# First full raw-Bass version of the fused layernorm, channel-softmax attention, shared feed-forward and top-2 routed expert block

A Trainium2 kernel in raw Bass, reviewed for correctness before it was run.

## The reference

~~~python
import numpy as np
import jax
import jax.numpy as jnp
def _softmax(x, axis=-1):
    return jax.nn.softmax(x, axis=axis)
def _gelu(x):
    return jax.nn.gelu(x, approximate=True)
def _silu(x):
    return jax.nn.silu(x)
def _sigmoid(x):
    return jax.nn.sigmoid(x)
def _layernorm(x, axis=-1, eps=1e-05):
    m = jnp.mean(x, axis=axis, keepdims=True)
    v = jnp.var(x, axis=axis, keepdims=True)
    return (x - m) / jnp.sqrt(v + eps)
def _scatter_add(tgt, idx, src, axis=0):
    return tgt.at[idx].add(src)
def _segment_sum(src, seg, n):
    return jax.ops.segment_sum(src, seg, n)
kernel_name = 'mk_prb_d1_jaxref_r8_3d9be5'
def setup_inputs(seed: int=0):
    np.random.seed(seed)
    _w = jnp.asarray
    def _L0_attn_setup():
        import jax, jax.numpy as jnp
        import numpy as np
        HEADS = 16
        key = jax.random.key(seed)
        k1, k2, k3, k4 = jax.random.split(key, 4)
        C, T, E = (8, 512, 128)
        D = E // HEADS
        x = jax.random.normal(k1, (C, T, E), dtype=jnp.float32)
        Wq = jax.random.normal(k2, (D, D), dtype=jnp.float32) * (1.0 / np.sqrt(D))
        Wk = jax.random.normal(k3, (D, D), dtype=jnp.float32) * (1.0 / np.sqrt(D))
        Wv = jax.random.normal(k4, (D, D), dtype=jnp.float32) * (1.0 / np.sqrt(D))
        return {'x': x, 'Wq': Wq, 'Wk': Wk, 'Wv': Wv}
    _L0_attn_in = _L0_attn_setup()
    def _L0_ffn_setup():
        import jax, jax.numpy as jnp
        import numpy as np
        DIM = 128
        INTER = 176
        N_EXPERTS = 16
        TOPK = 2
        N_SHARED = 2
        SHARED_INTER = N_SHARED * INTER
        ROUTE_SCALE = 1.0
        key = jax.random.key(seed)
        ks = jax.random.split(key, 16)
        s = 0.02
        return {'x': jax.random.normal(ks[0], (2, 256, DIM), dtype=jnp.float32), 'gate_w': jax.random.normal(ks[1], (DIM, N_EXPERTS), dtype=jnp.float32) * s, 'gate_b': jnp.zeros((N_EXPERTS,), dtype=jnp.float32), 'w1': jax.random.normal(ks[2], (N_EXPERTS, DIM, INTER), dtype=jnp.float32) * s, 'b1': jnp.zeros((N_EXPERTS, INTER), dtype=jnp.float32), 'w3': jax.random.normal(ks[3], (N_EXPERTS, DIM, INTER), dtype=jnp.float32) * s, 'b3': jnp.zeros((N_EXPERTS, INTER), dtype=jnp.float32), 'w2': jax.random.normal(ks[4], (N_EXPERTS, INTER, DIM), dtype=jnp.float32) * s, 'b2': jnp.zeros((N_EXPERTS, DIM), dtype=jnp.float32), 'sw1': jax.random.normal(ks[5], (DIM, SHARED_INTER), dtype=jnp.float32) * s, 'sb1': jax.random.normal(ks[6], (SHARED_INTER,), dtype=jnp.float32) * s, 'sw3': jax.random.normal(ks[7], (DIM, SHARED_INTER), dtype=jnp.float32) * s, 'sb3': jax.random.normal(ks[8], (SHARED_INTER,), dtype=jnp.float32) * s, 'sw2': jax.random.normal(ks[9], (SHARED_INTER, DIM), dtype=jnp.float32) * s, 'sb2': jax.random.normal(ks[10], (DIM,), dtype=jnp.float32) * s}
    _L0_ffn_in = _L0_ffn_setup()
    _d = {'L0_attn_x': _L0_attn_in['x'], 'L0_attn_Wq': _L0_attn_in['Wq'], 'L0_attn_Wk': _L0_attn_in['Wk'], 'L0_attn_Wv': _L0_attn_in['Wv'], 'L0_ffn_gate_w': _L0_ffn_in['gate_w'], 'L0_ffn_gate_b': _L0_ffn_in['gate_b'], 'L0_ffn_w1': _L0_ffn_in['w1'], 'L0_ffn_b1': _L0_ffn_in['b1'], 'L0_ffn_w3': _L0_ffn_in['w3'], 'L0_ffn_b3': _L0_ffn_in['b3'], 'L0_ffn_w2': _L0_ffn_in['w2'], 'L0_ffn_b2': _L0_ffn_in['b2'], 'L0_ffn_sw1': _L0_ffn_in['sw1'], 'L0_ffn_sb1': _L0_ffn_in['sb1'], 'L0_ffn_sw3': _L0_ffn_in['sw3'], 'L0_ffn_sb3': _L0_ffn_in['sb3'], 'L0_ffn_sw2': _L0_ffn_in['sw2'], 'L0_ffn_sb2': _L0_ffn_in['sb2']}
    _x0 = _d['L0_attn_x']
    _d['L0_attn_x'] = jax.random.normal(jax.random.fold_in(jax.random.key(seed), 1), (16, 256, 128), dtype=_x0.dtype)
    del _x0
    return _d
def reference(L0_attn_x, L0_attn_Wq, L0_attn_Wk, L0_attn_Wv, L0_ffn_gate_w, L0_ffn_gate_b, L0_ffn_w1, L0_ffn_b1, L0_ffn_w3, L0_ffn_b3, L0_ffn_w2, L0_ffn_b2, L0_ffn_sw1, L0_ffn_sb1, L0_ffn_sw3, L0_ffn_sb3, L0_ffn_sw2, L0_ffn_sb2):
    def _L0_attn_ref(x, Wq, Wk, Wv):
        import jax, jax.numpy as jnp
        import numpy as np
        HEADS = 16
        C, T, E = x.shape
        H = HEADS
        D = E // H
        xr = x.reshape(C, T, H, D)
        q = jnp.einsum('cthd,ed->cthe', xr, Wq)
        k = jnp.einsum('cthd,ed->cthe', xr, Wk)
        v = jnp.einsum('cthd,ed->cthe', xr, Wv)
        diag_scores = jnp.einsum('cthd,cthd->cth', q, k) / jnp.sqrt(jnp.asarray(E, x.dtype))
        probs = jax.nn.softmax(diag_scores, axis=0)
        vsum = v.sum(axis=1)
        attn = probs[..., None] * vsum[:, None, :, :]
        return attn.reshape(C, T, E)
    def _L0_ffn_ref(x, gate_w, gate_b, w1, b1, w3, b3, w2, b2, sw1, sb1, sw3, sb3, sw2, sb2):
        import jax, jax.numpy as jnp
        import numpy as np
        DIM = 128
        INTER = 176
        N_EXPERTS = 16
        TOPK = 2
        N_SHARED = 2
        SHARED_INTER = N_SHARED * INTER
        ROUTE_SCALE = 1.0
        shape = x.shape
        xf = x.reshape(-1, DIM)
        logits = xf @ gate_w + gate_b
        scores = jax.nn.softmax(logits.astype(jnp.float32), axis=-1)
        top_vals, top_idx = jax.lax.top_k(scores, TOPK)
        weights = (top_vals * ROUTE_SCALE).astype(x.dtype)
        cw = (jax.nn.one_hot(top_idx, N_EXPERTS, dtype=x.dtype) * weights[..., None]).sum(axis=1)
        h = jnp.einsum('td,edh->teh', xf, w1) + b1
        g = jnp.einsum('td,edh->teh', xf, w3) + b3
        a = jax.nn.silu(h) * g
        y = jnp.einsum('teh,ehd,te->td', a, w2, cw) + cw @ b2
        z = jax.nn.silu(xf @ sw1 + sb1) * (xf @ sw3 + sb3) @ sw2 + sb2
        return (y + z).reshape(shape)
    x = L0_attn_x
    xn = _layernorm(x, axis=-1)
    x = x + _L0_attn_ref(xn, L0_attn_Wq, L0_attn_Wk, L0_attn_Wv) + _L0_ffn_ref(xn, L0_ffn_gate_w, L0_ffn_gate_b, L0_ffn_w1, L0_ffn_b1, L0_ffn_w3, L0_ffn_b3, L0_ffn_w2, L0_ffn_b2, L0_ffn_sw1, L0_ffn_sb1, L0_ffn_sw3, L0_ffn_sb3, L0_ffn_sw2, L0_ffn_sb2)
    return x
_drawn_inputs = setup_inputs
def setup_inputs(seed=0):
    import zlib
    import numpy as np
    out = dict(_drawn_inputs(seed))
    spreads = {'L0_ffn_gate_b': (0.0, 0.8),
     'L0_ffn_b1': (0.0, 0.8),
     'L0_ffn_b3': (0.0, 0.8),
     'L0_ffn_b2': (0.0, 0.8)}
    factors = {'L0_ffn_gate_w': 7.468,
     'L0_ffn_w1': 8.0,
     'L0_ffn_w3': 8.0,
     'L0_ffn_w2': 8.0,
     'L0_ffn_sw1': 8.0,
     'L0_ffn_sb1': 8.0,
     'L0_ffn_sw3': 8.0,
     'L0_ffn_sb3': 8.0,
     'L0_ffn_sw2': 8.0,
     'L0_ffn_sb2': 18.143}
    for name, (base, spread) in spreads.items():
        noise = np.random.default_rng([zlib.crc32(name.encode()), seed]).standard_normal(out[name].shape)
        drawn = base * np.exp(spread * noise) if base else spread * noise
        out[name] = jnp.asarray(drawn.astype(out[name].dtype))
    for name, factor in factors.items():
        out[name] = (out[name] * factor).astype(out[name].dtype)
    return out
~~~

## The kernel

A first version; none has passed the check yet.

The kernel computes the whole layer in one launch, with one instruction stream per engine and hand-placed semaphores. It normalises and transposes tokens, forms attention scores from a block-diagonal Wq^T Wk, and ranks the tokens of the top-2 experts with triangular-matrix counts. It scatters token rows into 80 expert-sorted slots of 128 rows and runs the shared network while that routing settles. The 80 expert tiles then pass through a five-engine software pipeline whose steady state is a rolled loop with peeled ends. Weighted rows are scattered back to DRAM and summed with the residual.

~~~python
import concourse.bass as bass
from concourse import mybir
from contextlib import ExitStack
ALU = mybir.AluOpType
ACT = mybir.ActivationFunctionType
AX = mybir.AxisListType
F32 = mybir.dt.float32
BF16 = mybir.dt.bfloat16
I32 = mybir.dt.int32
U32 = mybir.dt.uint32
P = 128
C, T = 16, 256
N = C * T
NT = N // P
GT = 4
NG = NT // GT
GW = GT * P
H, D = 16, 8
NE, F = 16, 176
FH = F // 2
F2 = 2 * F
SF = 352
SCH = [(0, 128), (128, 128), (256, 96)]
NB = len(SCH)
NS = 80
UN = 8
ROW = P + 2
EPS = 1e-5
BIG = 3.0e38
NBIAS = NE * (F2 + P)
K_ID, K_BLK, K_U, K_ONE = 0, 128, 256, 384
K_BO = 512
K_REV = K_BO + H
K_TILE = K_REV + NE
K_TOK = K_TILE + NS
K_PAD = K_TOK + NT
K_EPS = K_PAD + NS
KW = K_EPS + 2
NY = 2 * N + NS * P
class Chain:
    def __init__(self, eng, sem):
        self.eng, self.sem, self.base, self.n = eng, sem, 0, 0
    def did(self, ins):
        ins.then_inc(self.sem, 1)
        self.n += 1
    def sync(self, ins=None):
        if ins is not None:
            self.did(ins)
        self.eng.wait_ge(self.sem, self.base + self.n)
    def turn(self, start, it, per):
        self.base, self.n = start + it * per, 0
    def after(self, total):
        self.base, self.n = 0, total
def build(nc, d):
    ctx = ExitStack()
    with ctx:
        def sb(name, shape, dt=F32):
            return ctx.enter_context(nc.sbuf_tensor(name, shape, dt))
        def sem(name):
            return ctx.enter_context(nc.semaphore(name))
        xslot = nc.dram_tensor("xslot", (NS * P, ROW), F32).ap()
        ydram = nc.dram_tensor("ydram", (NY, P), F32).ap()
        bdram = nc.dram_tensor("bdram", (3, NBIAS), BF16).ap()
        kc = sb("kc", [P, KW])
        ubf = sb("ubf", [P, P], BF16)
        obf = sb("obf", [P, P], BF16)
        X = sb("X", [P, NT, P])
        XR = sb("XR", [P, NT, ROW])
        xnT = sb("xnT", [P, N])
        xns = sb("xns", [P, 2, GT, P])
        xTs = sb("xTs", [P, 2, GW])
        prod = sb("prod", [P, 2, GW])
        st = sb("st", [P, NT, 6])
        mv = sb("mv", [P, NT, 2])
        rstd = sb("rstd", [P, NT])
        xsum = sb("xsum", [P, C])
        wqk = sb("wqk", [P, 3, P])
        wbd = sb("wbd", [P, 3, P])
        mbd = sb("mbd", [P, P])
        gw = sb("gw", [P, NE])
        gb = sb("gb", [P, NE])
        sb2 = sb("sb2", [P, P])
        sw1 = sb("sw1", [P, SF])
        sw3 = sb("sw3", [P, SF])
        sw2 = sb("sw2", [P, NB, P])
        sbc = sb("sbc", [P, NB, 2])
        fw = sb("fw", [P, NS * ROW])
        fill = fw[:, :].rearrange("p (s r) -> p s r", r=ROW)
        w13 = fw[:, 0:NE * F2]
        w2 = fw[0:FH, NE * F2:NE * (F2 + 2 * P)]
        braw = sb("braw", [P, NBIAS // P])
        bres = sb("bres", [P, NBIAS // P])
        bprt = sb("bprt", [P, 3, NBIAS // P], BF16)
        bsp = sb("bsp", [3, NBIAS], BF16)
        Vb = sb("Vb", [P, C, P])
        lg = sb("lg", [P, NT, NE])
        ex = sb("ex", [P, NT, NE])
        sd = sb("sd", [P, C, 2 * H])
        pr = sb("pr", [P, C, 2 * H])
        at = sb("at", [P, 2, 2, P])
        eq = sb("eq", [P, NT, NE])
        lg2 = sb("lg2", [P, NT, NE])
        m1 = sb("m1", [P, NT, NE])
        m2 = sb("m2", [P, NT, NE])
        mbf = sb("mbf", [P, NT, NE], BF16)
        tj = sb("tj", [P, NE, NT])
        gj = sb("gj", [P, NE, NT])
        one = sb("one", [P, NE * NT])
        slot = sb("slot", [P, NT, NE])
        sm = sb("sm", [P, 8, NT])
        se = sb("se", [P, 8, NE])
        ntl = sb("ntl", [P, NE], I32)
        idx = sb("idx", [P, 2, NT], I32)
        ecmp = sb("ecmp", [1, NS, NE])
        emf = sb("emf", [1, NS])
        emi = sb("emi", [1, NS], I32)
        sS = sb("sS", [P, 2, NB, GW])
        sG = sb("sG", [P, 2, NB, GW])
        Qv = sG[:].rearrange("p b c w -> p (b c w)")[:, 0:C * P].rearrange("p (c e) -> p c e", c=C)
        yl = sS[:].rearrange("p b c w -> p (b c w)")[:, 0:4 * GW].rearrange("p (b k w) -> p b k w", b=2, k=2)
        ob = sS[:].rearrange("p b c w -> p (b c w)")[:, 4 * GW:6 * GW].rearrange("p (b w) -> p b w", b=2)
        RX = sb("RX", [P, UN, ROW])
        meta = sb("meta", [P, UN, 2])
        xTs_w = xTs[:].rearrange("p b w -> p (b w)")
        rxT = xTs_w[:, 0:2 * P].rearrange("p (b w) -> p b w", b=2)
        sg = xTs_w[:, 2 * P:2 * P + 2 * F].rearrange("p (b w) -> p b w", b=2)
        ra = xTs_w[:, 2 * P + 2 * F:2 * P + 4 * F].rearrange("p (b w) -> p b w", b=2)
        raT = sb("raT", [FH, 2, 2 * P])
        yb = sb("yb", [P, UN, P])
        PS = ctx.enter_context(nc.psum_tensor("PS", [P, 8, 512], F32))
        MX, MX2, R1, R2, SUM, CW1, CW2 = range(7)
        NEX, TLF, PIN, BAS, OFF = range(5)
        ident = kc[:, K_ID:K_ID + P]
        rev_b = kc[:, K_REV:K_REV + NE].rearrange("p (a e) -> p a e", a=1).to_broadcast([P, NT, NE])
        def over_e(col):
            return col.rearrange("p (t a) -> p t a", a=1).to_broadcast([P, NT, NE])
        l_x = [sem(f"l_x{g}") for g in range(NG)]
        x_in = sem("x_in")
        l_kc, l_ws, l_sh, l_w13, l_w2, l_b = (sem(n) for n in ("l_kc", "l_ws", "l_sh", "l_w13", "l_w2", "l_b"))
        cd, ca, cp = sem("cd"), sem("ca"), sem("cp")
        k_bf, k_wbd, k_mbd, k_bprt = sem("k_bf"), sem("k_wbd"), sem("k_mbd"), sem("k_bprt")
        d_bst, d_bld, d_fill = sem("d_bst"), sem("d_bld"), sem("d_fill")
        s_var, s_std, s_xn, s_xr, s_tp, s_xt, s_xc = (sem(n) for n in ("s_var", "s_std", "s_xn", "s_xr", "s_tp", "s_xt", "s_xc"))
        s_y, s_pr, s_sc = sem("s_y"), sem("s_pr"), sem("s_sc")
        s_lg, s_dl, s_ds, s_exg, s_exa, s_q, s_v, s_vb = (sem(n) for n in ("s_lg", "s_dl", "s_ds", "s_exg", "s_exa", "s_q", "s_v", "s_vb"))
        s_m, s_rk, s_em, s_idx, s_cw = (sem(n) for n in ("s_m", "s_rk", "s_em", "s_idx", "s_cw"))
        s_up, s_sg, s_sm, s_z, s_za = (sem(n) for n in ("s_up", "s_sg", "s_sm", "s_z", "s_za"))
        s_at, s_ax, s_x2 = sem("s_at"), sem("s_ax"), sem("s_x2")
        d_sc = [sem("d_sc0"), sem("d_sc1")]
        d_rx = [sem(f"d_rx{u}") for u in range(UN)]
        d_y = [sem(f"d_y{u}") for u in range(UN)]
        r_meta, r_tp, r_xt, r_up, r_sg, r_a, r_at, r_att, r_dn, r_y = (
            sem(n) for n in ("r_meta", "r_tp", "r_xt", "r_up", "r_sg", "r_a", "r_at", "r_att", "r_dn", "r_y"))
        d_yl = [sem("d_yl0"), sem("d_yl1")]
        d_o = [sem("d_o0"), sem("d_o1")]
        s_f1, s_f2 = sem("s_f1"), sem("s_f2")
        x_v = d["x"].rearrange("(t p) e -> p t e", p=P)
        out_v = d["out"].rearrange("(t p) e -> p t e", p=P)
        y_v = ydram[0:2 * N, :].rearrange("(k t p) e -> k p t e", k=2, p=P)
        xs_v = xslot.rearrange("(s p) r -> s p r", p=P)
        def j_turn(j, u, ahead):
            return loop_it[0] + (u + ahead) // UN
        loop_it = [None]
        def steps(eng, run, chain=None, per=0):
            turns = (NS - 4) // UN
            for j in (-1, 0, 1):
                run(j, j, True)
            start = chain.n if chain else 0
            with eng.Fori(0, turns) as it:
                loop_it[0] = it
                if chain:
                    chain.turn(start, it, per)
                for u in range(2, 2 + UN):
                    run(it * UN + u, u, False)
            if chain:
                chain.after(start + turns * per)
            for j in range(2 + turns * UN, NS + 4):
                run(j, j, True)
        def has(j, fixed):
            return not fixed or 0 <= j < NS
        block = ctx.enter_context(nc.Block())
        @block.sync
        def _(sp):
            sp.dma_start(kc[:], d["kc"]).then_inc(l_kc, 16)
            for g in range(NG):
                sp.dma_start(X[:, g * GT:(g + 1) * GT, :], x_v[:, g * GT:(g + 1) * GT, :]).then_inc(l_x[g], 16)
                if g == 0:
                    sp.dma_start(wqk[:].rearrange("p a b -> p (a b)"), d["wqk"]).then_inc(l_ws, 16)
                    sp.dma_start(gw[:], d["gate_w"]).then_inc(l_ws, 16)
                    sp.dma_start(gb[:], d["gate_b"].to_broadcast([P, NE])).then_inc(l_ws, 16)
                    sp.dma_start(sb2[:], d["sb2"].to_broadcast([P, P])).then_inc(l_ws, 16)
                    sp.dma_start(braw[:], d["biases"]).then_inc(l_b, 16)
            sp.dma_start(sw1[:], d["sw1"]).then_inc(l_sh, 16)
            sp.dma_start(sw3[:], d["sw3"]).then_inc(l_sh, 16)
            sp.dma_start(sw2[:, 0:2, :], d["sw2"][0:256, :].rearrange("(c p) n -> p c n", p=P)).then_inc(l_sh, 16)
            sp.dma_start(sw2[0:96, 2, :], d["sw2"][256:SF, :]).then_inc(l_sh, 16)
            sp.dma_start(sbc[:, 0:2, :], d["sb_a"]).then_inc(l_sh, 16)
            sp.dma_start(sbc[0:96, 2:3, :], d["sb_b"]).then_inc(l_sh, 16)
            for g in range(NG):
                sp.wait_ge(l_x[g], 16)
                sp.sem_inc(x_in, 1)
            sp.wait_ge(d_fill, 16)
            sp.dma_start(w13, d["w13"]).then_inc(l_w13, 16)
            sp.dma_start(w2, d["w2"]).then_inc(l_w2, 16)
            sp.wait_ge(k_bprt, 1)
            for k in range(3):
                sp.dma_start(bdram[k].rearrange("(p w) -> p w", p=P), bprt[:, k, :]).then_inc(d_bst, 16)
            sp.wait_ge(d_bst, 48)
            sp.dma_start(bsp[:], bdram).then_inc(d_bld, 16)
            sp.wait_ge(d_sc[0], 16 * NT)
            sp.wait_ge(d_sc[1], 16 * NT)
            def load(j, u, turn):
                if turn is not None:
                    sp.wait_ge(r_tp, j - UN + 1)
                    sp.wait_ge(r_meta, j - UN + 1)
                sp.dma_start(RX[:, u, :], xs_v[j]).then_inc(d_rx[u], 16)
            for u in range(UN):
                load(u, u, None)
            with sp.Fori(0, NS // UN - 1) as it:
                for u in range(UN):
                    load((it + 1) * UN + u, u, it)
            for u in range(UN):
                sp.wait_ge(d_y[u], 16 * (NS // UN))
            def fetch(g, b, first):
                if not first:
                    sp.wait_ge(s_f2, g - 1)
                sp.dma_start(yl[:, b, 0, :].rearrange("p (t e) -> p t e", t=GT),
                             y_v[0][:, bass.ds(g * GT, GT), :]).then_inc(d_yl[b], 16)
                sp.dma_start(yl[:, b, 1, :].rearrange("p (t e) -> p t e", t=GT),
                             y_v[1][:, bass.ds(g * GT, GT), :]).then_inc(d_yl[b], 16)
            fetch(0, 0, True)
            fetch(1, 1, True)
            with sp.Fori(0, NG // 2 - 1) as it:
                for b in range(2):
                    fetch(it * 2 + 2 + b, b, False)
            for b in range(2):
                sp.wait_ge(d_o[b], 16 * (NG // 2))
        @block.gpsimd
        def _(pool):
            ch = Chain(pool, cp)
            pool.memset(one[:], 1.0)
            ch.did(pool.memset(fw[:, :], 0.0))
            pool.wait_ge(l_kc, 16)
            ch.sync()
            ch.did(pool.tensor_copy(fill[:, :, P:P + 1].bitcast(I32),
                                    kc[:, K_PAD:K_PAD + NS].bitcast(I32).rearrange("p (s a) -> p s a", a=1)))
            ch.did(pool.tensor_copy(XR[:, :, P:P + 1].bitcast(I32),
                                    kc[:, K_TOK:K_TOK + NT].bitcast(I32).rearrange("p (s a) -> p s a", a=1)))
            ch.sync()
            pool.dma_start(xslot.rearrange("(p s) r -> p (s r)", p=P),
                           fw[:, :]).then_inc(d_fill, 16)
            with pool.Fori(0, NG // 2) as it:
                for b in range(2):
                    g = it * 2 + b
                    pool.wait_ge(s_xn, g + 1)
                    pool.tensor_copy(XR[:, bass.ds(g * GT, GT), 0:P], xns[:, b]).then_inc(s_xr, 1)
                    pool.wait_ge(s_xt, 2 * g + 2)
                    pool.tensor_copy(xnT[:, bass.ds(g * GW, GW)], xTs[:, b]).then_inc(s_xc, 1)
            pool.tensor_tensor(Qv, xsum[:].rearrange("p (c a) -> p c a", a=1).to_broadcast([P, C, P]),
                               wbd[:, 2:3, :].to_broadcast([P, C, P]), ALU.mult).then_inc(s_q, 1)
            pool.tensor_tensor(X[:], X[:], sb2[:].rearrange("p (a e) -> p a e", a=1).to_broadcast([P, NT, P]),
                               ALU.add).then_inc(s_x2, 1)
            pool.wait_ge(d_fill, 16)
            pool.wait_ge(s_idx, 2)
            for k in range(2):
                pool.wait_ge(s_cw, k + 1)
                for t in range(NT):
                    pool.indirect_dma_start(xslot, bass.IndirectOffsetOnAxis(ap=idx[:, k, t:t + 1], axis=0),
                                            XR[:, t, :], None).then_inc(d_sc[k], 16)
            def run(j, u, fixed):
                if has(j + 1, fixed):
                    v = (u + 1) % UN
                    turn = (j + 1) // UN if fixed else None
                    pool.wait_ge(d_rx[v], 16 * (turn + 1) if fixed else j_turn(j, u, 1) * 16 + 16)
                    pool.wait_ge(d_y[v], 16 * turn if fixed else j_turn(j, u, 1) * 16)
                    pool.tensor_copy(meta[:, v, :], RX[:, v, P:ROW]).then_inc(r_meta, 1)
                if has(j - 3, fixed):
                    v = (u - 3) % UN
                    pool.wait_ge(r_y, j - 2)
                    pool.wait_ge(r_meta, j - 2)
                    pool.indirect_dma_start(ydram, bass.IndirectOffsetOnAxis(ap=meta[:, v, 0:1].bitcast(I32), axis=0),
                                            yb[:, v, :], None).then_inc(d_y[v], 16)
            steps(pool, run)
            with pool.Fori(0, NG // 2) as it:
                for b in range(2):
                    g = it * 2 + b
                    pool.wait_ge(d_yl[b], it * 32 + 32)
                    pool.tensor_tensor(yl[:, b, 0, :], yl[:, b, 0, :], yl[:, b, 1, :], ALU.add).then_inc(s_f1, 1)
        @block.vector
        def _(dve):
            ch = Chain(dve, cd)
            dve.wait_ge(l_kc, 16)
            dve.tensor_copy(ubf[:], kc[:, K_U:K_U + P])
            dve.tensor_copy(obf[:], kc[:, K_ONE:K_ONE + P]).then_inc(k_bf, 1)
            with dve.Fori(0, NG) as g:
                dve.wait_ge(x_in, g + 1)
                for t in range(GT):
                    ins = dve.bn_stats(st[:, bass.ds(g * GT + t, 1), :].rearrange("p a s -> p (a s)"),
                                       X[:, bass.ds(g * GT + t, 1), :].rearrange("p a s -> p (a s)"))
                ch.turn(0, g, 1)
                ch.sync(ins)
                for t in range(GT):
                    ins = dve.bn_aggr(mv[:, bass.ds(g * GT + t, 1), :].rearrange("p a s -> p (a s)"),
                                      st[:, bass.ds(g * GT + t, 1), :].rearrange("p a s -> p (a s)"))
                ins.then_inc(s_var, 1)
            ch.after(NG)
            dve.wait_ge(l_ws, 64)
            dve.tensor_tensor(wbd[:], wqk[:], kc[:, K_BLK:K_BLK + P].rearrange("p (a b) -> p a b", a=1)
                              .to_broadcast([P, 3, P]), ALU.mult).then_inc(k_wbd, 1)
            dve.wait_ge(s_std, 1)
            ch.sync(dve.reciprocal(rstd[:], rstd[:]))
            def norm(g, b, first):
                if not first:
                    dve.wait_ge(s_tp, g - 1)
                    dve.wait_ge(s_xr, g - 1)
                for t in range(GT):
                    ins = dve.tensor_scalar(
                        xns[:, b, t, :], X[:, bass.ds(g * GT + t, 1), :].rearrange("p a s -> p (a s)"),
                        mv[:, bass.ds(g * GT + t, 1), 0:1].rearrange("p a s -> p (a s)"),
                        rstd[:, bass.ds(g * GT + t, 1)], ALU.subtract, ALU.mult)
                ins.then_inc(s_xn, 1)
            def products(g, b, first):
                dve.wait_ge(s_y, g + 1)
                if not first:
                    dve.wait_ge(s_sc, g - 1)
                dve.tensor_tensor(prod[:, b, :], PS[:, 2 + b, :], xTs[:, b, :], ALU.mult).then_inc(s_pr, 1)
            norm(0, 0, True)
            norm(1, 1, True)
            for b in range(2):
                norm(2 + b, b, False)
                products(b, b, True)
            with dve.Fori(1, NG // 2 - 1) as it:
                for b in range(2):
                    norm(it * 2 + 2 + b, b, False)
                    products(it * 2 + b, b, False)
            for b in range(2):
                products(NG - 2 + b, b, False)
            dve.wait_ge(s_sc, NG)
            psL = PS[:, 4, :].rearrange("p (t e) -> p t e", e=NE)
            psS = PS[:, 5, :].rearrange("p (c r) -> p c r", c=C)
            dve.tensor_tensor(lg[:], psL, gb[:].rearrange("p (a e) -> p a e", a=1).to_broadcast([P, NT, NE]),
                              ALU.add).then_inc(s_lg, 1)
            mxa = se[:, 6:8, :].rearrange("p a e -> p (a e)")
            ch.did(dve.tensor_reduce(mxa, psS.rearrange("p c r -> p r c"), AX.X, ALU.max))
            dve.wait_ge(s_lg, 1)
            ch.sync(dve.tensor_reduce(sm[:, MX, :], lg[:], AX.X, ALU.max))
            dve.tensor_tensor(ex[:], lg[:], over_e(sm[:, MX, :]), ALU.subtract).then_inc(s_dl, 1)
            dve.tensor_tensor(sd[:], psS, mxa.rearrange("p (a r) -> p a r", a=1).to_broadcast([P, C, 2 * H]),
                              ALU.subtract).then_inc(s_ds, 1)
            def pick(logits, mx, r, m):
                ch.sync(dve.tensor_tensor(eq[:], logits[:], over_e(sm[:, mx, :]), ALU.is_equal))
                ch.sync(dve.tensor_tensor(eq[:], eq[:], rev_b, ALU.mult))
                ch.sync(dve.tensor_reduce(sm[:, r, :], eq[:], AX.X, ALU.max))
                ch.sync(dve.tensor_tensor(m[:], over_e(sm[:, r, :]), rev_b, ALU.is_equal))
            pick(lg, MX, R1, m1)
            ch.sync(dve.scalar_tensor_tensor(out=lg2[:].rearrange("p t e -> p (t e)"), in0=m1[:].rearrange("p t e -> p (t e)"),
                                             scalar=-BIG, in1=lg[:].rearrange("p t e -> p (t e)"), op0=ALU.mult, op1=ALU.add))
            ch.sync(dve.tensor_reduce(sm[:, MX2, :], lg2[:], AX.X, ALU.max))
            pick(lg2, MX2, R2, m2)
            dve.tensor_tensor(mbf[:], m1[:], m2[:], ALU.add).then_inc(s_m, 1)
            dve.wait_ge(s_exg, 1)
            ch.did(dve.tensor_reduce(sm[:, SUM, :], ex[:], AX.X, ALU.add))
            ch.sync(dve.tensor_tensor(eq[:], ex[:], m2[:], ALU.mult))
            ch.did(dve.tensor_reduce(sm[:, CW2, :], eq[:], AX.X, ALU.add))
            ch.sync(dve.reciprocal(sm[:, CW1, :], sm[:, SUM, :]))
            ch.did(dve.tensor_tensor(sm[:, CW2, :], sm[:, CW2, :], sm[:, CW1, :], ALU.mult))
            dve.tensor_copy(XR[:, :, P + 1:P + 2], sm[:, CW1, :].rearrange("p (t a) -> p t a", a=1)).then_inc(s_cw, 1)
            dve.wait_ge(s_rk, 1)
            ch.sync(dve.tensor_copy(tj[:], PS[:, 7, :].rearrange("p (t e) -> p e t", e=NE)))
            tjf, gjf = tj[:].rearrange("p e t -> p (e t)"), gj[:].rearrange("p e t -> p (e t)")
            ch.did(dve.tensor_tensor_scan(gjf, one[:], tjf, 0.0, ALU.mult, ALU.add))
            ch.sync(dve.tensor_reduce(se[:, NEX, :], tj[:], AX.X, ALU.add))
            ch.did(dve.tensor_tensor(gj[:], gj[:], tj[:], ALU.subtract))
            ch.sync(dve.tensor_scalar(ntl[:], se[:, NEX, :], 127.0, None, ALU.add))
            ch.sync(dve.tensor_scalar(ntl[:], ntl[:], 7, None, ALU.arith_shift_right))
            ch.sync(dve.tensor_copy(se[:, TLF, :], ntl[:]))
            ch.sync(dve.tensor_tensor_scan(se[:, PIN, :], one[:, 0:NE], se[:, TLF, :], 0.0, ALU.mult, ALU.add))
            ch.sync(dve.tensor_tensor(se[:, BAS, :], se[:, PIN, :], se[:, TLF, :], ALU.subtract))
            ch.sync(dve.scalar_tensor_tensor(out=se[:, OFF, :], in0=se[:, BAS, :], scalar=float(P),
                                             in1=gj[:, :, 0], op0=ALU.mult, op1=ALU.subtract))
            ch.sync(dve.tensor_tensor(slot[:], gj[:].rearrange("p e t -> p t e"),
                                      se[:, OFF:OFF + 1, :].to_broadcast([P, NT, NE]), ALU.add))
            ch.sync(dve.tensor_tensor(slot[:], slot[:], PS[:, 6, :].rearrange("p (t e) -> p t e", e=NE), ALU.add))
            ch.did(dve.tensor_tensor(eq[:], slot[:], m1[:], ALU.mult))
            ch.sync(dve.tensor_tensor(lg2[:], slot[:], m2[:], ALU.mult))
            ch.did(dve.tensor_reduce(sm[:, R1, :], eq[:], AX.X, ALU.add))
            ch.sync(dve.tensor_reduce(sm[:, R2, :], lg2[:], AX.X, ALU.add))
            dve.tensor_copy(idx[:, 0, :], sm[:, R1, :]).then_inc(s_idx, 1)
            dve.tensor_copy(idx[:, 1, :], sm[:, R2, :]).then_inc(s_idx, 1)
            ch.sync(dve.tensor_tensor(
                ecmp[:], kc[0:1, K_TILE:K_TILE + NS].rearrange("p (s a) -> p s a", a=1).to_broadcast([1, NS, NE]),
                se[0:1, PIN:PIN + 1, :].to_broadcast([1, NS, NE]), ALU.is_ge))
            ch.sync(dve.tensor_reduce(emf[:], ecmp[:], AX.X, ALU.add))
            dve.tensor_scalar(emi[:], emf[:], float(NE - 1), None, ALU.min).then_inc(s_em, 1)
            dve.wait_ge(l_b, 16)
            ch.sync(dve.tensor_copy(bprt[:, 0, :], braw[:]))
            ch.sync(dve.tensor_tensor(bres[:], braw[:], bprt[:, 0, :], ALU.subtract))
            ch.sync(dve.tensor_copy(bprt[:, 1, :], bres[:]))
            ch.sync(dve.tensor_tensor(bres[:], bres[:], bprt[:, 1, :], ALU.subtract))
            dve.tensor_copy(bprt[:, 2, :], bres[:]).then_inc(k_bprt, 1)
            def gated(g, b):
                for c, (_, m) in enumerate(SCH):
                    dve.wait_ge(s_sg, 2 * (g * NB + c) + 2)
                    dve.tensor_tensor(sS[0:m, b, c, :], sS[0:m, b, c, :], sG[0:m, b, c, :], ALU.mult).then_inc(s_sm, 1)
            def add_z(g, b):
                dve.wait_ge(s_z, g + 1)
                v = X[:, bass.ds(g * GT, GT), :].rearrange("p t e -> p (t e)")
                dve.tensor_tensor(v, PS[:, 4 + b, :], v, ALU.add).then_inc(s_za, 1)
            gated(0, 0)
            gated(1, 1)
            dve.wait_ge(s_x2, 1)
            add_z(0, 0)
            add_z(1, 1)
            dve.wait_ge(d_sc[0], 16 * NT)
            rowno = XR[:, :, P:P + 1].bitcast(I32)
            ch.did(dve.tensor_scalar(rowno, rowno, N, None, ALU.add))
            dve.wait_ge(cd, ch.n)
            dve.tensor_copy(XR[:, :, P + 1:P + 2], sm[:, CW2, :].rearrange("p (t a) -> p t a", a=1)).then_inc(s_cw, 1)
            dve.wait_ge(s_exa, 1)
            asum = se[:, 4:6, :].rearrange("p a e -> p (a e)")
            ch.sync(dve.tensor_reduce(asum, pr[:].rearrange("p c r -> p r c"), AX.X, ALU.add))
            ch.sync(dve.reciprocal(asum, asum))
            ch.sync(dve.tensor_tensor(pr[:], pr[:], asum.rearrange("p (a r) -> p a r", a=1).to_broadcast([P, C, 2 * H]), ALU.mult))
            dve.wait_ge(s_vb, C // GT)
            dve.wait_ge(s_za, 2)
            start = ch.n
            with dve.Fori(0, C) as c:
                ch.turn(start, c, 2)
                prv = pr[:, bass.ds(c, 1), :].rearrange("p a (b h) -> p (a b) h", b=2).rearrange(
                    "p b (h a) -> p b h a", a=1).to_broadcast([P, 2, H, D])
                vbv = Vb[:, bass.ds(c, 1), :].rearrange("p a (h e) -> p a h e", h=H).to_broadcast([P, 2, H, D])
                ch.sync(dve.tensor_tensor(at[:, 0].rearrange("p b (h e) -> p b h e", h=H), prv, vbv, ALU.mult))
                xv = X[:, bass.ds(c * 2, 2), :]
                ch.sync(dve.tensor_tensor(xv, xv, at[:, 0], ALU.add))
            ch.after(start + 2 * C)
            with dve.Fori(1, NG // 2) as it:
                for b in range(2):
                    gated(it * 2 + b, b)
                for b in range(2):
                    add_z(it * 2 + b, b)
            def run(j, u, fixed):
                if has(j - 0, fixed):
                    b = u % 2
                    dve.wait_ge(r_sg, j + 1)
                    dve.wait_ge(r_at, max(j - 1, 0) if fixed else j - 1)
                    dve.tensor_tensor(ra[:, b, :], sg[:, b, :], PS[:, 2 + b, F:F2], ALU.mult).then_inc(r_a, 1)
                if has(j - 2, fixed):
                    b, v = u % 2, (u - 2) % UN
                    dve.wait_ge(r_dn, j - 1)
                    dve.wait_ge(r_meta, j - 1)
                    if not fixed:
                        dve.wait_ge(d_y[v], j_turn(j, u, -2) * 16)
                    elif j - 2 >= UN:
                        dve.wait_ge(d_y[v], 16 * ((j - 2) // UN))
                    dve.tensor_scalar(yb[:, v, :], PS[:, 6 + b, 0:P], meta[:, v, 1:2], None, ALU.mult).then_inc(r_y, 1)
            steps(dve, run)
            with dve.Fori(0, NG // 2) as it:
                for b in range(2):
                    g = it * 2 + b
                    dve.wait_ge(s_f1, g + 1)
                    dve.wait_ge(d_o[b], it * 16)
                    dve.tensor_tensor(ob[:, b, :], yl[:, b, 0, :],
                                      X[:, bass.ds(g * GT, GT), :].rearrange("p t e -> p (t e)"), ALU.add).then_inc(s_f2, 1)
        @block.scalar
        def _(act):
            act.wait_ge(s_var, NG)
            act.wait_ge(l_kc, 16)
            act.activation(rstd[:], mv[:, :, 1:2].rearrange("p t a -> p (t a)"), ACT.Sqrt,
                           bias=kc[:, K_EPS:K_EPS + 1]).then_inc(s_std, 1)
            act.wait_ge(k_mbd, 1)
            act.activation(mbd[:], PS[:, 6, 0:P], ACT.Copy).then_inc(k_mbd, 1)
            def out_xt(g, b, first):
                act.wait_ge(s_tp, g + 1)
                if not first:
                    act.wait_ge(s_y, g - 1)
                    act.wait_ge(s_pr, g - 1)
                    act.wait_ge(s_xc, g - 1)
                for k in range(2):
                    act.activation(xTs[:, b, k * T:(k + 1) * T], PS[:, b, k * T:(k + 1) * T], ACT.Copy,
                                   accum_out=xsum[:, bass.ds(g * 2 + k, 1)]).then_inc(s_xt, 1)
            out_xt(0, 0, True)
            out_xt(1, 1, True)
            with act.Fori(1, NG // 2) as it:
                for b in range(2):
                    out_xt(it * 2 + b, b, False)
            act.wait_ge(s_dl, 1)
            act.activation(ex[:].rearrange("p t e -> p (t e)"), ex[:].rearrange("p t e -> p (t e)"), ACT.Exp).then_inc(s_exg, 1)
            act.wait_ge(s_ds, 1)
            act.activation(pr[:].rearrange("p c r -> p (c r)"), sd[:].rearrange("p c r -> p (c r)"), ACT.Exp,
                           scale=float(P) ** -0.5).then_inc(s_exa, 1)
            for q, bank in enumerate((6, 7, 4, 5)):
                act.wait_ge(s_v, q + 1)
                act.activation(Vb[:, GT * q:GT * q + GT, :].rearrange("p c e -> p (c e)"), PS[:, bank, :],
                               ACT.Copy).then_inc(s_vb, 1)
            def gates(g, b, first):
                for c, (_, m) in enumerate(SCH):
                    k = c % 2 if b == 0 else (c + 1) % 2
                    act.wait_ge(s_up, g * NB + c + 1)
                    if not first:
                        act.wait_ge(s_z, g - 1)
                    act.activation(sS[0:m, b, c, :], PS[0:m, k, :], ACT.Silu, bias=sbc[0:m, c, 0:1]).then_inc(s_sg, 1)
                    act.activation(sG[0:m, b, c, :], PS[0:m, 2 + k, :], ACT.Identity, bias=sbc[0:m, c, 1:2]).then_inc(s_sg, 1)
            act.wait_ge(l_sh, 96)
            gates(0, 0, True)
            gates(1, 1, True)
            with act.Fori(1, NG // 2) as it:
                for b in range(2):
                    gates(it * 2 + b, b, False)
            def run(j, u, fixed):
                if has(j + 1, fixed):
                    b = (u + 1) % 2
                    act.wait_ge(r_tp, j + 2)
                    act.wait_ge(r_up, max(j, 0) if fixed else j)
                    act.activation(rxT[:, b, :], PS[:, b, 0:P], ACT.Copy).then_inc(r_xt, 1)
                if has(j, fixed):
                    b = u % 2
                    act.wait_ge(r_up, j + 1)
                    act.wait_ge(r_a, max(j - 1, 0) if fixed else j - 1)
                    act.activation(sg[:, b, :], PS[:, 2 + b, 0:F], ACT.Silu).then_inc(r_sg, 1)
                if has(j - 1, fixed):
                    b = (u - 1) % 2
                    act.wait_ge(r_at, j)
                    act.wait_ge(r_dn, max(j - 2, 0) if fixed else j - 2)
                    act.activation(raT[:, b, :], PS[0:FH, 4 + b, 0:2 * P], ACT.Copy).then_inc(r_att, 1)
            steps(act, run)
            with act.Fori(0, NG // 2) as it:
                for b in range(2):
                    g = it * 2 + b
                    act.wait_ge(s_f2, g + 1)
                    act.dma_start(out_v[:, bass.ds(g * GT, GT), :], ob[:, b, :].rearrange("p (t e) -> p t e", t=GT)).then_inc(d_o[b], 16)
        @block.tensor
        def _(pe):
            pe.wait_ge(k_wbd, 1)
            pe.matmul(PS[:, 6, 0:P], wbd[:, 0, :], wbd[:, 1, :], start=True, stop=True).then_inc(k_mbd, 1)
            pe.wait_ge(l_ws, 64)
            pe.wait_ge(k_mbd, 2)
            def turn(g, b, first):
                pe.wait_ge(s_xn, g + 1)
                if not first:
                    pe.wait_ge(s_xt, 2 * g - 2)
                for t in range(GT):
                    ins = pe.transpose(PS[:, b, t * P:(t + 1) * P], xns[:, b, t, :], ident)
                ins.then_inc(s_tp, 1)
            def project(g, b, first):
                pe.wait_ge(s_xt, 2 * g + 2)
                if not first:
                    pe.wait_ge(s_pr, g - 1)
                for t in range(GT):
                    pe.matmul(PS[:, 4, bass.ds((g * GT + t) * NE, NE)], xTs[:, b, t * P:(t + 1) * P], gw[:],
                              start=True, stop=True)
                pe.matmul(PS[:, 2 + b, :], mbd[:], xTs[:, b, :], start=True, stop=True).then_inc(s_y, 1)
            def scores(g, b):
                pe.wait_ge(s_pr, g + 1)
                for t in range(GT):
                    ins = pe.matmul(PS[:, 5, bass.ds((g * GT + t) * H, H)], prod[:, b, t * P:(t + 1) * P],
                                    kc[:, K_BO:K_BO + H], start=True, stop=True)
                ins.then_inc(s_sc, 1)
            def groups(it, first):
                for b in range(2):
                    turn(it * 2 + b, b, first)
                for b in range(2):
                    project(it * 2 + b, b, first)
                for b in range(2):
                    scores(it * 2 + b, b)
            groups(0, True)
            with pe.Fori(1, NG // 2) as it:
                groups(it, False)
            pe.wait_ge(s_q, 1)
            for q, bank in enumerate((6, 7, 4, 5)):
                if bank == 4:
                    pe.wait_ge(s_lg, 1)
                    pe.wait_ge(s_ds, 1)
                pe.matmul(PS[:, bank, :], kc[:, K_ONE:K_ONE + P], Qv[:, GT * q:GT * q + GT, :].rearrange("p c e -> p (c e)"),
                          start=True, stop=True).then_inc(s_v, 1)
            def up(g, b, first):
                for c, (f, m) in enumerate(SCH):
                    k = c % 2 if b == 0 else (c + 1) % 2
                    n = g * NB + c
                    if not (first and b == 0 and c < 2):
                        pe.wait_ge(s_sg, 2 * n - 2)
                    xv = xnT[:, bass.ds(g * GW, GW)]
                    pe.matmul(PS[0:m, k, :], sw1[:, f:f + m], xv, start=True, stop=True)
                    pe.matmul(PS[0:m, 2 + k, :], sw3[:, f:f + m], xv, start=True, stop=True).then_inc(s_up, 1)
            def down(g, b, first):
                pe.wait_ge(s_sm, g * NB + NB)
                if not first:
                    pe.wait_ge(s_za, g - 1)
                for t in range(GT):
                    for c, (_, m) in enumerate(SCH):
                        ins = pe.matmul(PS[:, 4 + b, t * P:(t + 1) * P], sS[0:m, b, c, t * P:(t + 1) * P],
                                        sw2[0:m, c, :], start=(c == 0), stop=(c == NB - 1))
                ins.then_inc(s_z, 1)
            pe.wait_ge(s_xc, NG)
            pe.wait_ge(l_sh, 96)
            up(0, 0, True)
            up(1, 1, True)
            pe.wait_ge(k_bf, 1)
            pe.wait_ge(s_m, 1)
            pe.wait_ge(s_vb, C // GT)
            mk = mbf[:].rearrange("p t e -> p (t e)")
            pe.matmul(PS[:, 6, :], ubf[:], mk, start=True, stop=True)
            pe.matmul(PS[:, 7, :], obf[:], mk, start=True, stop=True).then_inc(s_rk, 1)
            down(0, 0, True)
            down(1, 1, True)
            with pe.Fori(1, NG // 2) as it:
                for b in range(2):
                    up(it * 2 + b, b, False)
                for b in range(2):
                    down(it * 2 + b, b, False)
            pe.wait_ge(l_w13, 16)
            pe.wait_ge(l_w2, 16)
            pe.wait_ge(d_bld, 16)
            pe.wait_ge(s_em, 1)
            pe.wait_ge(s_sg, 2 * NG * NB)
            pe.wait_ge(s_za, NG)
            def expert(j):
                if isinstance(j, int):
                    return pe.value_load(emi[0:1, j:j + 1], min_val=0, max_val=NE - 1)
                return pe.value_load(emi[0:1, bass.ds(j, 1)], min_val=0, max_val=NE - 1)
            def run(j, u, fixed):
                if has(j + 1, fixed):
                    b, v = (u + 1) % 2, (u + 1) % UN
                    pe.wait_ge(d_rx[v], 16 * ((j + 1) // UN + 1) if fixed else j_turn(j, u, 1) * 16 + 16)
                    pe.wait_ge(r_xt, max(j, 0) if fixed else j)
                    pe.transpose(PS[:, b, 0:P], RX[:, v, 0:P], ident).then_inc(r_tp, 1)
                if has(j, fixed):
                    b = u % 2
                    e = expert(j)
                    pe.wait_ge(r_xt, j + 1)
                    pe.wait_ge(r_a, max(j - 1, 0) if fixed else j - 1)
                    pe.matmul(PS[:, 2 + b, 0:F2], obf[0:3, :], bsp[:, bass.ds(e * F2, F2)], start=True, stop=False)
                    pe.matmul(PS[:, 2 + b, 0:F2], rxT[:, b, :], w13[:, bass.ds(e * F2, F2)], start=False,
                              stop=True).then_inc(r_up, 1)
                if has(j - 1, fixed):
                    b = (u - 1) % 2
                    pe.wait_ge(r_a, j)
                    pe.wait_ge(r_att, max(j - 2, 0) if fixed else j - 2)
                    pe.transpose(PS[0:FH, 4 + b, 0:P], ra[:, b, 0:FH], ident)
                    pe.transpose(PS[0:FH, 4 + b, P:2 * P], ra[:, b, FH:F], ident).then_inc(r_at, 1)
                if has(j - 2, fixed):
                    b = u % 2
                    e = expert(j - 2)
                    pe.wait_ge(r_att, j - 1)
                    pe.wait_ge(r_y, max(j - 3, 0) if fixed else j - 3)
                    pe.matmul(PS[:, 6 + b, 0:P], obf[0:3, :], bsp[:, bass.ds(e * P + NE * F2, P)], start=True, stop=False)
                    for k in range(2):
                        ins = pe.matmul(PS[:, 6 + b, 0:P], raT[:, b, k * P:(k + 1) * P],
                                        w2[:, bass.ds(e * 2 * P + k * P, P)], start=False, stop=(k == 1))
                    ins.then_inc(r_dn, 1)
            steps(pe, run)
def constants():
    import numpy as np
    k = np.zeros((P, KW), np.float32)
    i, j = np.arange(P)[:, None], np.arange(P)[None, :]
    k[:, K_ID:K_ID + P] = i == j
    k[:, K_BLK:K_BLK + P] = i // D == j // D
    k[:, K_U:K_U + P] = i < j
    k[:, K_ONE:K_ONE + P] = 1
    k[:, K_BO:K_BO + H] = i // D == np.arange(H)[None, :]
    k[:, K_REV:K_REV + NE] = NE - np.arange(NE)
    k[:, K_TILE:K_TILE + NS] = np.arange(NS)
    kb = k.view(np.int32)
    kb[:, K_TOK:K_TOK + NT] = i + P * np.arange(NT)[None, :]
    kb[:, K_PAD:K_PAD + NS] = 2 * N + i * NS + np.arange(NS)[None, :]
    k[:, K_EPS] = EPS
    return k
def arrays_of(inp):
    import numpy as np
    a = {n: np.asarray(v) for n, v in inp.items()}
    f = "L0_ffn_"
    w13 = np.concatenate([a[f + "w1"], a[f + "w3"]], axis=2)
    b13 = np.concatenate([a[f + "b1"], a[f + "b3"]], axis=1)
    r = {
        "x": a["L0_attn_x"].reshape(N, P),
        "kc": constants(),
        "wqk": np.concatenate([np.tile(a["L0_attn_Wq"], (H, H)), np.tile(a["L0_attn_Wk"], (H, H)),
                               np.tile(a["L0_attn_Wv"].T, (H, H))], axis=1),
        "gate_w": a[f + "gate_w"], "gate_b": a[f + "gate_b"].reshape(1, NE),
        "sb2": a[f + "sb2"].reshape(1, P),
        "biases": np.concatenate([b13.reshape(-1), a[f + "b2"].reshape(-1)]).reshape(P, NBIAS // P),
        "sw1": a[f + "sw1"], "sw3": a[f + "sw3"], "sw2": a[f + "sw2"],
        "sb_a": np.stack([a[f + "sb1"][:256].reshape(2, P).T, a[f + "sb3"][:256].reshape(2, P).T], axis=2),
        "sb_b": np.stack([a[f + "sb1"][256:], a[f + "sb3"][256:]], axis=1)[:, None, :],
        "w13": w13.transpose(1, 0, 2).reshape(P, NE * F2),
        "w2": a[f + "w2"].reshape(NE, 2, FH, P).transpose(2, 0, 1, 3).reshape(FH, NE * 2 * P),
    }
    return {n: np.ascontiguousarray(v) for n, v in r.items()}
def program(arrays):
    import concourse.bacc as bacc
    nc = bacc.Bacc("TRN2", target_bir_lowering=False, num_devices=1)
    d = {n: nc.dram_tensor(f"in_{n}", v.shape, mybir.dt.from_np(v.dtype), kind="ExternalInput").ap()
         for n, v in arrays.items()}
    d["out"] = nc.dram_tensor("out_0", (N, P), F32, kind="ExternalOutput").ap()
    build(nc, d)
    return nc
def kernel(**inputs):
    from concourse.bass_utils import run_bass_kernel_spmd
    arrays = arrays_of(inputs)
    nc = program(arrays)
    r = run_bass_kernel_spmd(nc, [{f"in_{n}": v for n, v in arrays.items()}], core_ids=[0])
    return r.results[0]["out_0"].reshape(C, T, P)
~~~

## The check

The check is the build for the chip, then a run in the instruction-level simulator with its race detector on. The run must end, and the outputs must be finite and agree with the reference within bounds. The ways it can end:

A. it passes
B. a data race: two accesses to the same memory (SBUF, PSUM or DRAM) that nothing orders, a PSUM bank conflict among them
C. a semaphore race: a wait that different increments can meet, or an increment or clear that is not ordered with a wait and can change what the wait sees
D. deadlock or hang: instructions wait on each other for ever, whether the build finds the cycle, the simulator stops, or the run times out
E. NaN or inf turns up in an output or on the way
F. wrong values: finite, but they differ from the reference by more than the check allows
G. a read of memory that was never written or still holds another tile's data, or an access out of bounds
H. the build refuses the kernel: no space, an operand or instruction that the hardware rules do not allow, or a check of the builder such as low-precision accumulation
I. the chip stops the program with an error

## The review, before the run

**Space.** The SBUF tensors add up to about 211,200 bytes per partition. The Trainium skill's SBUF page gives about 208 KiB (212,992 bytes) usable, so it fits narrowly. PSUM takes exactly eight banks, and about 90 semaphores are used.

**Normalise and transpose.** `xns[b]` is reused after `s_tp` and `s_xr` reach g-1. Bank b is reused after `s_xt` reaches 2g-2. `xTs[b]` is reused after `s_y`, `s_pr` and `s_xc` reach g-1. Each bound covers group g-2. DVE issues 2 + 2 + 4 norms and 2 + 4 + 2 products, eight of each. Safe.

**Scatter source.** Nothing waits for `s_xr` to reach 8. However, `pe.wait_ge(s_xc, NG)` covers the last XR copy through Pool order, and that reaches Pool again through `s_rk` and `s_idx`. Safe.

**Banks 4 to 7.** The V matmuls into banks 4 and 5 wait for `s_lg` and `s_ds`, the rank matmuls for `s_vb`, and the routed stage for `s_za`, `s_sg` and `s_em`. No two engines meet on one bank.

**Shared network.** Pair n uses banks n%2 and 2+n%2 after `s_sg` reaches 2n-2. `down` waits for three `s_sm` per group and for `s_za`. No cycle of waits was found.

**Aliases.** Qv in sG is finished at `s_v`, fw at `d_fill`, and yl/ob in sS at the final `d_y` waits. All are ordered.

**Routing arithmetic.** Slot is 128·base + prefix + rank. Sixteen experts need at most 80 tiles. Pad rows carry weight 0 and unique rows from 2N up. Row numbers stay below 2^24. The bias is split into three bf16 parts, which keeps fp32 accuracy.

**Routed pipeline.** `steps` peels j = -1, 0, 1, then runs `for u in range(2, 2 + UN)` over nine turns (j = 2 to 73), then j = 74 to 83. `has` is `not fixed or 0 <= j < NS`, so every stage inside the loop is unconditional. The loop therefore requires each stage's tile number to be at least 0 when j = 2.

- PE, ACT and DVE use j+1, j, j-1 and j-2, so their lowest tile is 0. Safe.
- Pool uses `has(j - 3, fixed)`. At it = 0, u = 2 the tile is -1, and the stage still runs.

In that trip v = (2-3) % 8 = 7. `pool.wait_ge(r_y, j - 2)` and `pool.wait_ge(r_meta, j - 2)` both wait for 0 and pass at once. Pool then issues `indirect_dma_start(ydram, ... meta[:, v, 0:1].bitcast(I32) ..., yb[:, v, :], None)` on slot 7.

At that point only `meta[:, 0:4]` has been written. Slot 7 is first written when j = 6, and Pool cannot get there before tile 0 passes `r_y`. `yb[:, 7]` is first written for tile 7. Neither buffer aliases another tensor, so both hold the simulator's NaN fill. As an int32 row number, a NaN such as 0x7fc00000 is 2,143,289,344, while ydram has NY = 18,432 rows.

The count agrees: the loop issues tiles -1 to 70 (72 scatters) and the tail issues 71 to 79 (9). That makes 81 scatters for 80 tiles.

If the bad index were tolerated, `d_y[7]` would run 16 ahead. DVE's write of `yb[:, 7]` for tile 7 waits for `d_y[7]` at 0, so it would be unordered against the stray read. That would be a race, but a later one.

**Other pipeline slots.** RX, rxT, sg, ra, raT and banks 0 to 7 each wait for the tile two or eight back. The `d_rx` turns are right, including u+1 = 8 to 10.

**Residual doubts.** These are rearranges that merge a size-1 dim, dynamic pointer scalars, the tight SBUF, and whether back-to-back indirect scatters to xslot are judged by actual rows.

**Least trusted place.** Pool's `has(j - 3, fixed)` on the first rolled trip.

Chances: A 2%, B 11%, C 2%, D 3%, E 6%, F 2%, G 65%, H 7%, I 2%.

Forecast: G.

## The result

The version read memory that it had not written, or went out of bounds.

~~~text
RuntimeError: Attempt to read data for sbuf tensor meta (id: 59) accessed memory that's uninitialized
~~~

## The repair

A later version passed the same check. Against the failing version:

~~~diff
--- before.py
+++ after.py
@@ -163,18 +163,18 @@
         loop_it = [None]
         def steps(eng, run, chain=None, per=0):
             turns = (NS - 4) // UN
-            for j in (-1, 0, 1):
+            for j in range(-1, 3):
                 run(j, j, True)
             start = chain.n if chain else 0
             with eng.Fori(0, turns) as it:
                 loop_it[0] = it
                 if chain:
                     chain.turn(start, it, per)
-                for u in range(2, 2 + UN):
+                for u in range(3, 3 + UN):
                     run(it * UN + u, u, False)
             if chain:
                 chain.after(start + turns * per)
-            for j in range(2 + turns * UN, NS + 4):
+            for j in range(3 + turns * UN, NS + 4):
                 run(j, j, True)
         def has(j, fixed):
             return not fixed or 0 <= j < NS
~~~

## Which parts matter

Each of these was run through the same check:

- only the part of the repair at lines 166 to 166 (from `for j in (-1, 0, 1):`) of the failing version: read memory that it had not written, or went out of bounds, as before
- only the part of the repair at lines 173 to 173 (from `for u in range(2, 2 + UN):`) of the failing version: deadlocked ("DeadlockException: Deadlock detected! / simulate(): machine quiescent with 5 timeline(s) still parked — deadlock: /   core 0 I-1270: parked on SemWait { wait: SyncWait { sync_type: semaphore, id: 178, ant_name: Some("r_sg"), wait_mode: sem_ge_reg, wait_value: None, wait_reg: Some("DVE_tmp_1266") }, receive_overhead_ns: 11 }")
- only the part of the repair at lines 177 to 177 (from `for j in range(2 + turns * UN, NS + 4):`) of the failing version: read memory that it had not written, or went out of bounds, as before
- the repair without its part at lines 166 to 166 (from `for j in (-1, 0, 1):`) of the failing version: deadlocked ("DeadlockException: Deadlock detected! / simulate(): machine quiescent with 5 timeline(s) still parked — deadlock: /   core 0 I-1262: parked on SemWait { wait: SyncWait { sync_type: semaphore, id: 178, ant_name: Some("r_sg"), wait_mode: sem_ge_reg, wait_value: None, wait_reg: Some("DVE_tmp_1258") }, receive_overhead_ns: 11 }")
- the repair without its part at lines 173 to 173 (from `for u in range(2, 2 + UN):`) of the failing version: read memory that it had not written, or went out of bounds, as before
- the repair without its part at lines 177 to 177 (from `for j in range(2 + turns * UN, NS + 4):`) of the failing version: failed with a data race ("PsumBankConflict: PSUM bank conflict (core 0): PE WRITE(PS) and the earlier Activation READ(PS) both use PSUM bank 1, partitions 0-31, and nothing orders them: the earlier instruction is Activation instruction #295 and engine PE is only synchronized with Activation instructions through #294. Two engines may not access one 2048-byte PSUM bank within the same 32-partition quadrant at the same time, reads included and whether or not their bytes overlap (here partitions 0-127 on Activation and 0-127 on PE): the bank is one single-ported RAM per partition and")

## Why

**The fault.** `steps` peels with `for j in (-1, 0, 1):` and starts its rolled loop at `for u in range(2, 2 + UN):`, so the loop's first trip is j = 2. Inside the loop `fixed` is False and `has` returns True for every stage, whatever the tile number. The loop must therefore start where even the deepest stage has a tile of at least 0.

PE and Vector reach back to j-2, which is tile 0 at j = 2, and Activation to j-1. Pool reaches back to j-3 through `if has(j - 3, fixed):`, which is tile -1.

**Order of events on Pool.**
- Through j = 2 Pool copies metadata for tiles 0, 1, 2 and 3, so only slots 0 to 3 of `meta` are written.
- In the same trip, v = (2 - 3) % 8 = 7. `pool.wait_ge(r_y, j - 2)` and `pool.wait_ge(r_meta, j - 2)` both ask for 0 and hold nothing back.
- The scatter takes its row numbers from `meta[:, v, 0:1].bitcast(I32)`. Slot 7 is first written for tile 7, at j = 6, later on the same engine.

This gives the message about uninitialised `meta`. The message names the tensor, not the instruction. The only other read of `meta`, on Vector, is at tile 0 in that trip and waits for `r_meta` at 1.

**The repair.** Line 173 removes the fault: the loop becomes j = 3 to 74, and Pool's scatter starts at tile 0. At j = 2, now peeled, `has(-1, True)` is False. All three shown runs that keep the old line 173 fail as before.

Lines 166 and 177 remove no fault alone, but line 173 needs both, because j must run through every value once.

- **Line 173 without line 166** skips j = 2, and both such runs deadlocked.
  - After the peel, `r_tp`, `r_xt` and `r_meta` stand at 3.
  - At j = 3 PE transposes tile 4, raising `r_tp` to 4, then waits for `r_xt` at 4. Activation waits for `r_tp` at 5 before the copy that would raise `r_xt` to 4. The fifth `r_tp` increment lies behind PE's wait.
  - Vector waits for `r_sg`, as the tool reports; by the code the target is 4. Pool waits for `r_y` at 1. SP stops at `r_tp` 5, for its load of tile 12. That makes five parked timelines.
- **Lines 166 and 173 without line 177** repeat j = 74.
  - PE transposes tile 75 into bank 1 a second time.
  - Its waits on `r_xt` by then reach only 75, which covers Activation's reads through tile 74. The read of tile 75 out of bank 1 would raise it to 76, and no wait covers it. This fits the reported conflict on bank 1.

**Cure, not silence.** The failing version would issue 72 scatters in the loop (tiles -1 to 70) and 9 in the tail, 81 for 80 tiles. The repaired one issues 72 (tiles 0 to 71) and 8. The stray scatter and its extra increment on `d_y[7]` are gone. No line of the repair is unrelated.

**Not settled.** No run shows what the stray scatter would have done had the read been allowed.

## On a chip

The code points to real harm, though no chip run is shown: slot 7 of `meta` would hold leftover bits, and the scatter would use them as row numbers, writing leftover `yb` data into rows of `ydram` or outside it. No real row is in `ydram` yet, but the next scatters do not wait for this one. The skill's page on debugging hangs gives an invalid DMA address as a likely cause of an aborted DMA and a hang. By the code, the extra increment on `d_y[7]` would also let later waits on that slot pass one DMA early.

## The review in hindsight

The forecast was right, and the cause was named in full. The deciding step was to read `has` as unconditional inside the rolled loop, turn that into a requirement (every stage's tile at least 0 at j = 2), and test each engine's deepest offset against it. Pool's j-3 was the only one that failed.

Two further steps closed it. The review evaluated Pool's two waits at j = 2 and found that both asked for 0. It also listed which slots of `meta` had been written by then.

The count of 81 scatters for 80 tiles confirmed the finding independently. The review carried the index on to an out-of-range row number, but the tool stopped earlier, at the read of `meta`; both fall under the same letter.

## What to carry to other kernels

When a software pipeline has peeled ends and a rolled middle whose guards are off, compute the lowest tile number of every stage on every engine for the loop's first trip; the loop must not start at a step below the deepest look-back. A wait whose target works out to 0 on that trip protects nothing. When the loop's start moves, move the peel's end and the tail's start with it: in the runs here, with line 173 changed, skipping j = 2 deadlocked, and repeating j = 74 with nothing skipped gave a PSUM bank conflict.
